# A change to a kernel

A Trainium2 kernel in raw Bass. Each change is traced through the code before it is run; then its result is given, and at the end why.

## The inputs

The reference program's inputs, by name, type and shape:

~~~text
L0_attn_query: float32 [16, 256, 128]
L0_attn_key: float32 [2, 256, 128]
L0_attn_value: float32 [2, 256, 128]
L0_attn_in_proj_weight: float32 [384, 128]
L0_attn_out_proj_weight: float32 [128, 128]
L0_ffn_router_w: float32 [8, 128]
L0_ffn_expert_fc: float32 [8, 128, 512]
L0_ffn_expert_proj: float32 [8, 128, 512]
L1_attn_key_in: float32 [8, 256, 128]
L1_attn_value: float32 [8, 256, 128]
L1_attn_qkv_w: float32 [384, 128]
L1_attn_qkv_b: float32 [384]
L1_attn_off_w: float32 [32, 128]
L1_attn_lin2_w: float32 [1, 32]
L1_attn_lin2_b: float32 [1]
L1_ffn_gate_w: float32 [8, 128]
L1_ffn_ln_w: float32 [128]
L1_ffn_ln_b: float32 [128]
L1_ffn_fc1s: float32 [8, 512, 128]
L1_ffn_b1s: float32 [8, 512]
L1_ffn_fc2s: float32 [8, 128, 512]
L1_ffn_b2s: float32 [8, 128]
~~~

## The kernel

This version passes the check below. Parts that the changes do not touch are left out, as marked.

~~~python
import concourse.bass as bass
from concourse import mybir
from contextlib import ExitStack
f32 = mybir.dt.float32
bf16 = mybir.dt.bfloat16
f16 = mybir.dt.float16
i32 = mybir.dt.int32
ALU = mybir.AluOpType
ACT = mybir.ActivationFunctionType
AX = mybir.AxisListType
D = 128
T = 256
NTOK = 4096
NB = NTOK // T
NT = NTOK // 128
H0 = 16
DH0 = D // H0
BIG = 1e30
MINUS_ONE_TWICE = -1.0058441162109375
EPS = 1e-5
class Seq:
    def __init__(self, j, k):
        self.n = 2 * j + k
        self.half = j + k // 2
        self.p = k % 2
class Quad:
    def __init__(self, j, k):
        self.n = 4 * j + k
        self.four = j + k // 4
        self.q, self.p = k % 4, k % 2
def later(s, n=2):
    return not (isinstance(s.n, int) and s.n < n)
class Steps:
    def __init__(self, eng, sem, seq, total):
        self.eng, self.sem, self.base, self.total, self.done = eng, sem, seq.n * total, total, 0
    def __call__(self, ins):
        self.done += 1
        assert self.done <= self.total
        ins.then_inc(self.sem, 1)
        self.eng.wait_ge(self.sem, self.base + self.done)
def hold(A, eng):
    eng.sem_inc(A["held"], 1)
def attention0(nc, A, x, xT_in, x1d, qkd, wqkvT, woT, wo_cols, routerT, logits, preload, NB=NB):
    ctx = ExitStack()
    with ctx:
        def sb(name, shape, dt=f32):
            return ctx.enter_context(nc.sbuf_tensor("a0_" + name, shape, dt))
        def sem(name):
            A["a0_sems"].append(ctx.enter_context(nc.semaphore("a0_" + name)))
            return A["a0_sems"][-1]
        ident, identb = A["ident"], A["identb"]
        HP = H0 // 2
        NQ = 5
        wq = sb("wq", [D, 3 * D])
        wc = sb("wc", [D, D])
        wr = sb("wr", [D, 8])
        wrc = sb("wrc", [D, 8])
        centre = sb("centre", [D, D])
        won = sb("won", [D, D + 8])
        maskA = sb("maskA", [128, 2, 128], bf16)
        xT = sb("xT", [D, NTOK])
        xall = sb("xall", [128, NT, D])
        hml = [sb(f"hml{p}", [128, 6, T], bf16) for p in range(2)]
        rest = sb("rest", [128, 2, T])
        va = [sb(f"va{q}", [128, 2 * HP, 64]) for q in range(3)]
        qs = [sb(f"qs{q}", [128, HP, T], bf16) for q in range(NQ)]
        ks = [sb(f"ks{q}", [128, HP, T], bf16) for q in range(NQ)]
        mx = [sb(f"mx{p}", [128, 2, 51]) for p in range(2)]
        mhi = [sb(f"mhi{p}", [2 * HP, 2, 128], bf16) for p in range(2)]
        mlo = [sb(f"mlo{p}", [2 * HP, 2, 128], bf16) for p in range(2)]
        pr = [sb(f"pr{u}", [128, 2, 4, 128]) for u in range(HP)]
        oT = sb("oT", [128, T])
        rc = sb("rc", [128, 2, 8])
        on = sb("on", [128, 2, 2, 8, DH0])
        onT = sb("onT", [D, T])
        y = sb("y", [128, 2, D])
        st, mv, ve = sb("st", [128, 2, 6]), sb("mv", [128, 2, 2]), sb("ve", [128, 2, 1])
        rs, nr = sb("rs", [128, 2, 1]), sb("nr", [128, 2, 1])
        x1 = [sb(f"x1_{p}", [128, 2, D]) for p in range(2)]
        psR = ctx.enter_context(nc.psum_tensor("a0_psR", [128, 6, 512], f32))
        psO = ctx.enter_context(nc.psum_tensor("a0_psO", [128, 512], f32))
        psM = ctx.enter_context(nc.psum_tensor("a0_psM", [128, 512], f32))
        CHUNKS = ((0, 1), (1, 4), (4, 10), (10, NB))
        chunk_of = [c for c, (lo, hi) in enumerate(CHUNKS) for _ in range(lo, hi)]
        w_in, r_in, wq_scaled, centred = sem("w_in"), sem("r_in"), sem("wq_scaled"), sem("centred")
        consts, filled, ks_set, va_set = sem("consts"), sem("filled"), sem("ks_set"), sem("va_set")
        xT_in_sem = [sem(f"xT_in{c}") for c in range(len(CHUNKS))]
        x_in = [sem(f"x_in{c}") for c in range(2)]
        hml_out = [sem(f"hml_out{p}") for p in range(2)]
        stack_in = [sem(f"stack_in{q}") for q in range(NQ)]
        rows_in = [sem(f"rows_in{q}") for q in range(NQ)]
        x1_out = [sem(f"x1_out{p}") for p in range(2)]
        (qk_ps, qk_high, qk_rest, qk_mid, qk_low, v_ps, v_sb, a_ps, a_max, m_sb, mT_ps, mhi_sb, mlo_sb, s_ps, probs, masked,
         pv_done, o_sb, otr_ps, rc_sb, on_sb, onT_ps, onT_sb, y_ps, y_sb, st_sb, mv_sb, ve_sb, rs_sb, nr_sb, x1_sb, lg_sb,
         pre_ps, pre_sb) = (sem(n) for n in (
             "qk_ps qk_high qk_rest qk_mid qk_low v_ps v_sb a_ps a_max m_sb mT_ps mhi_sb mlo_sb s_ps probs masked "
             "pv_done o_sb otr_ps rc_sb on_sb onT_ps onT_sb y_ps y_sb st_sb mv_sb ve_sb rs_sb nr_sb x1_sb lg_sb "
             "pre_ps pre_sb").split())
        block = ctx.enter_context(nc.Block())
        def batch(b):
            return b if 0 <= b < NB else None
        def stages(i):
            return [batch(i + ahead) for ahead in (4, 1, 0, -1, -2)]
        def max_unit(i, s):
            b = batch(i + 1 if s < 3 else i + 2)
            return None if b is None else (b, s + 5 if s < 3 else s - 3)
        STEPS = range(-4, NB + 2)
# ... lines 108 to 115 left out
        def banks(reader, unit):
            return 2 * (place[reader.num, unit] % 3)
        def wait_banks_free(pe, reader, unit):
            n = place[reader.num, unit]
            if n >= 3:
                by, (b, u) = taken[n - 3]
                pe.wait_ge(by, HP * b + u + 1)
        @block.sync
        def _(sp):
# ... lines 125 to 132 left out
            def load_stacks(b):
                p = b % 2
                for x in range(2):
                    row = 64 * x
                    for n in (3, 2, 1):
                        for dst, c, r0 in ((qs, 0, 0), (ks, 1, 3 - n)):
                            src = qkd[p][c, r0:r0 + n].rearrange("r (d h) t -> (r d) h t", h=H0)
                            sp.dma_start(dst[b % NQ][row:row + 8 * n], src[:, HP * x:HP * x + HP, :]
                                         ).then_inc(stack_in[b % NQ], 16)
                        row += 8 * n
            for i in STEPS:
                P, V, B, F, G = stages(i)
                if P is not None:
                    if P >= 2:
                        sp.wait_ge(stack_in[(P - 2) % NQ], 16 * 12 * ((P - 2) // NQ + 1))
                    sp.wait_ge(qk_high, P + 1)
                    sp.wait_ge(qk_low, P + 1)
                    sp.dma_start(qkd[P % 2].rearrange("c r f t -> f (c r) t"), hml[P % 2][:]).then_inc(hml_out[P % 2], 16)
                if V is not None:
                    for parts, ready, a in ((mhi, mhi_sb, 0), (mlo, mlo_sb, 1)):
                        sp.wait_ge(ready, V + 1)
                        for h in range(2):
                            r = 64 * h + 48 + a
                            sp.dma_start(qs[V % NQ][r:r + 1], parts[V % 2][:, h, :]
                                         ).then_inc(rows_in[V % NQ], 16)
                if G is not None:
                    sp.wait_ge(x1_sb, G + 1)
                    sp.dma_start(x1v[G], x1[G % 2][:]).then_inc(x1_out[G % 2], 16)
                if P is not None:
                    sp.wait_ge(hml_out[P % 2], 16 * (P // 2 + 1))
                    if P >= NQ:
                        sp.wait_ge(s_ps, HP * (P - NQ + 1))
                    else:
                        sp.wait_ge(ks_set, 1)
                    load_stacks(P)
                if i in (-3, -2):
                    lo, hi = CHUNKS[i + 5]
                    sp.dma_start(xT[:, T * lo:T * hi], xT_in[:, T * lo:T * hi]).then_inc(xT_in_sem[i + 5], 16)
                if i in (-1, 2):
                    c = 0 if i < 0 else 1
                    rows = slice(NT // 2 * c, NT // 2 * c + NT // 2)
                    sp.dma_start(xall[:, rows, :], x.rearrange("(n p) d -> p n d", p=128)[:, rows, :]).then_inc(x_in[c], 16)
                if 2 <= i < 2 + E8:
                    preload(sp, i - 2)
            for p in range(2):
                sp.wait_ge(x1_out[p], 16 * (NB // 2))
        @block.gpsimd
        def _(pool):
            g = nc.gpsimd
            for m in (ident, identb):
                g.memset(m[:], 0.0)
            g.memset(maskA[:], 0.0)
            g.memset(A["below"][:], 1.0).then_inc(filled, 1)
            pool.wait_ge(filled, 1)
            g.affine_select(out=identb[:], in_=identb[:], pattern=[[-1, 128]], compare_op=ALU.not_equal, fill=1.0,
                            base=0, channel_multiplier=1)
            g.affine_select(out=maskA[:], in_=maskA[:], pattern=[[0, 2], [-1, 128]], compare_op=ALU.is_ge,
                            fill=-BIG, base=0, channel_multiplier=1)
            g.affine_select(out=ident[:], in_=ident[:], pattern=[[-1, 128]], compare_op=ALU.not_equal, fill=1.0,
                            base=0, channel_multiplier=1).then_inc(consts, 1)
            for q in range(NQ):
                ins = g.memset(ks[q][:].rearrange("p u t -> p (u t)").bitcast(f32), MINUS_ONE_TWICE)
            ins.then_inc(ks_set, 1)
            def causal(b, u):
                pool.wait_ge(probs, HP * b + u + 1)
                diagonal = pr[u][:].rearrange("p x (k e) q -> p (x k) e q", e=2)[:, :, 0, :]
                g.affine_select(out=diagonal, in_=diagonal, pattern=[[0, 4], [1, 128]], compare_op=ALU.is_ge,
                                fill=0.0, base=0, channel_multiplier=-1).then_inc(masked, 1)
            for i in STEPS:
                P, V, B, F, G = stages(i)
                for s in range(HP):
                    if s == 2 and P is not None:
                        pool.wait_ge(qk_rest, P + 1)
                        g.tensor_copy(hml[P % 2][:, 1:5:3, :], rest[:]).then_inc(qk_mid, 1)
                        pool.wait_ge(qk_mid, P + 1)
                        g.tensor_tensor(hml[P % 2][:, 2, :], rest[:, 0, :], hml[P % 2][:, 1, :], ALU.subtract)
                        g.tensor_tensor(hml[P % 2][:, 3, :], rest[:, 1, :], hml[P % 2][:, 4, :], ALU.subtract
                                        ).then_inc(qk_low, 1)
                    if B is not None:
                        causal(B, s)
                    if s == 2 and G is not None:
                        pool.wait_ge(ve_sb, G + 1)
                        if G >= 1:
                            pool.wait_ge(x1_sb, G)
                        g.tensor_tensor(rs[:], ve[:], A["mhalf"][:, 0:2], ALU.pow).then_inc(rs_sb, 1)
                        pool.wait_ge(rs_sb, G + 1)
                        for t in range(2):
                            ins = g.tensor_scalar(nr[:, t, :], mv[:, t, 0:1], -1.0, rs[:, t, :], ALU.mult, ALU.mult)
                        ins.then_inc(nr_sb, 1)
                if i == -3:
                    for q in range(3):
                        ins = g.memset(va[q][:], 0.0)
                    ins.then_inc(va_set, 1)
                    pool.wait_ge(va_set, 1)
                    for q in range(3):
                        ins = g.memset(va[q][:].rearrange("p n (x r) -> p n x r", x=2)[:, :, :, DH0], 1.0)
                    ins.then_inc(va_set, 1)
                if i == -2:
                    g.affine_select(out=A["below"][:], in_=A["below"][:], pattern=[[1, 128]], compare_op=ALU.is_gt,
                                    fill=0.0, base=0, channel_multiplier=-1)
                    g.memset(A["mhalf"][:], -0.5)
                    g.memset(A["zero"][:], 0.0)
                    g.memset(A["ones"][:], 1.0)
                    g.memset(A["onesb"][:], 1.0).then_inc(A["consts"], 1)
                    pool.wait_ge(A["consts"], 1)
        @block.tensor
        def _(pe):
            mm = nc.tensor.matmul
            pe.wait_ge(wq_scaled, 1)
            def half(x, n):
                return slice(64 * x, 64 * x + n)
            def router_weights():
                pe.wait_ge(centred, 1)
                pe.wait_ge(r_in, 48)
                mm(psO[:, 0:8], centre[:], wr[:], start=True, stop=True).then_inc(pre_ps, 1)
                pe.wait_ge(pre_sb, 1)
                mm(psO[:, 8:16], wc[:], wrc[:], start=True, stop=True).then_inc(pre_ps, 1)
            def max_mask(b, u):
                if u == 0:
                    pe.wait_ge(consts, 1)
                    pe.wait_ge(stack_in[b % NQ], 16 * 12 * (b // NQ + 1))
                wait_banks_free(pe, a_max, (b, u))
                r = banks(a_max, (b, u))
                for x in range(2):
                    mm(psR[:, r + x, 128:384], identb[:], maskA[:], start=True, stop=True)
            def max_scores(b, u):
                r, q, k = banks(a_max, (b, u)), qs[b % NQ], ks[b % NQ]
                for x in range(2):
                    mm(psR[:, r + x, T:384], q[half(x, 48), u, 0:128], k[half(x, 48), u, 0:128], start=False, stop=True,
                       skip_group_check=True, tile_position=(64 * x, 0))
                for x in range(2):
                    last = mm(psR[:, r + x, 0:T], q[half(x, 48), u, 128:T], k[half(x, 48), u, :], start=False, stop=True,
                              skip_group_check=True, tile_position=(64 * x, 0))
                last.then_inc(a_ps, 1)
            def exp_scores(b, u):
                if u == 0:
                    pe.wait_ge(rows_in[b % NQ], 64 * (b // NQ + 1))
                wait_banks_free(pe, probs, (b, u))
                r, q, k = banks(probs, (b, u)), qs[b % NQ], ks[b % NQ]
                for x in range(2):
                    mm(psR[:, r + x, 0:T], k[half(x, 50), u, 0:128], q[half(x, 50), u, :], start=True, stop=True,
                       tile_position=(64 * x, 0))
                for x in range(2):
                    last = mm(psR[:, r + x, T:384], k[half(x, 50), u, 128:T], q[half(x, 50), u, 128:T], start=True, stop=True,
                              tile_position=(64 * x, 0))
                last.then_inc(s_ps, 1)
            def weigh_values(b, g, x):
                for c in range(4):
                    u = 4 * g + c
                    mm(psO[32 * c:32 * c + 32, 0:T], va[b % 3][:, u, 16 * x:16 * x + 32],
                       pr[u][:, x, 0:2, :].rearrange("p k q -> p (k q)"), start=(x == 0), stop=True,
                       skip_group_check=True, tile_position=(0, 32 * c))
                for c in range(4):
                    u = 4 * g + c
                    last = mm(psO[32 * c:32 * c + 32, 128:T], va[b % 3][:, HP + u, 16 * x:16 * x + 32], pr[u][:, x, 2, :],
                              start=False, stop=True, skip_group_check=True, tile_position=(0, 32 * c))
                if x == 1:
                    last.then_inc(pv_done, 1)
            def tr(out, in_):
                return nc.tensor.transpose(out, in_, ident[:])
            def o_transpose(b, g):
                pe.wait_ge(o_sb, 2 * b + g + 1)
                for t in range(2):
                    last = tr(psO[:, 128 * t:128 * t + 128], oT[:, 128 * t:128 * t + 128])
                last.then_inc(otr_ps, 1)
            def out_project(b, t):
                tokens = slice(128 * t, 128 * t + 128)
                o = psM[:, 256 * t:256 * t + D + 8]
                mm(o[:, D:D + 8], xT[:, T * b + 128 * t:T * b + 128 * t + 128], wrc[:], start=True, stop=True)
                return mm(o, onT[:, tokens], won[:], start=False, stop=True, skip_group_check=True)
            for i in STEPS:
                P, V, B, F, G = stages(i)
# ... lines 305 to 378 left out
        def _(act):
# ... lines 380 to 382 left out
            def router_weights():
                act.wait_ge(pre_ps, 1)
                a.copy(wrc[:], psO[:, 0:8]).then_inc(pre_sb, 1)
                act.wait_ge(pre_ps, 2)
                a.copy(won[:, D:D + 8], psO[:, 8:16]).then_inc(pre_sb, 1)
            def values(b, g):
                act.wait_ge(pv_done, 2 * b + g + 1)
                if 2 * b + g >= 1:
                    act.wait_ge(otr_ps, 2 * b + g)
                a.copy(oT[:], psO[:, 0:T]).then_inc(o_sb, 1)
            for i in STEPS:
                P, V, B, F, G = stages(i)
                if i == -1:
                    router_weights()
                for s in range(HP):
# ... lines 398 to 424 left out
                    if B is not None:
# ... lines 426 to 428 left out
                        r = banks(probs, (B, s))
                        a.activation(pr[s][:, :, 0:3, :].rearrange("p x k q -> p x (k q)"), psR[:, r:r + 2, 0:384], ACT.Exp
                                     ).then_inc(probs, 1)
                    if s == 5 and G is not None:
# ... lines 433 to 440 left out
        def _(dve):
            v = nc.vector
            def normalise(b, g):
                dve.wait_ge(otr_ps, 2 * b + g + 1)
                o = psO[:, 0:T].rearrange("p (t n r) -> p t n r", t=2, r=16)
                v.reciprocal(rc[:], o[:, :, :, DH0]).then_inc(rc_sb, 1)
                dve.wait_ge(rc_sb, 2 * b + g + 1)
                if g == 0 and b >= 1:
                    dve.wait_ge(onT_ps, b)
                v.tensor_tensor(on[:, :, g], o[:, :, :, 0:DH0], rc[:].unsqueeze(3).broadcast_to([128, 2, 8, DH0]), ALU.mult
                                ).then_inc(on_sb, 1)
            def residual(b):
                dve.wait_ge(y_ps, b + 1)
                dve.wait_ge(x_in[2 * b // NB], 16)
                if b >= 1:
                    dve.wait_ge(x1_sb, b)
                o = psM[:].rearrange("p (t c) -> p t c", t=2)
                v.tensor_tensor(y[:], o[:, :, 0:D], xall[:, 2 * b:2 * b + 2, :], ALU.add).then_inc(y_sb, 1)
                v.tensor_copy(logits[:, 2 * b:2 * b + 2, :], o[:, :, D:D + 8]).then_inc(lg_sb, 1)
# ... lines 460 to 472 left out
            for i in STEPS:
                P, V, B, F, G = stages(i)
# ... lines 475 to 477 left out
                for s in range(HP):
# ... lines 479 to 504 left out
                    if m:
# ... lines 506 to 508 left out
                        if u == 0 and b >= 2:
                            dve.wait_ge(mT_ps, b - 1)
                        v.tensor_reduce(mx[b % 2][:, :, 2 * u:2 * u + 35:17], psR[:, r:r + 2, 0:384].rearrange("p x (k c) -> p x k c", c=128),
                                        AX.X, ALU.max).then_inc(a_max, 1)
E8 = 8
NS = NTOK // 128 + E8
F0 = 512
def rank_tokens(nc, pe, ps, ones, below, hot, done, start_wait=None):
    mm = nc.tensor.matmul
    for t in range(NT):
        n = NT - t
        src = hot[:, t, :].unsqueeze(1).broadcast_to([128, n, E8])
        last = mm(ps[:, t + 1:NT + 1, :], ones[:], src, start=(t == 0), stop=True, skip_group_check=True)
    mm(ps[:, 0:NT, :], below[:], hot[:], start=False, stop=True, skip_group_check=True).then_inc(done, 1)
def route0(nc, A, logits, slot, tile_expert, source):
    ctx = ExitStack()
    with ctx:
        def sb(name, shape, dt=f32):
            return ctx.enter_context(nc.sbuf_tensor("r0_" + name, shape, dt))
        def sem(name):
            return ctx.enter_context(nc.semaphore("r0_" + name))
        top = sb("top", [128, NT, 1])
        same = sb("same", [128, NT, E8])
# ... lines 532 to 537 left out
        ends = sb("ends", [128, E8])
        base = sb("base", [128, 1, E8])
        place = sb("place", [128, NT, E8])
        slotf = sb("slotf", [128, NT, 1])
# ... lines 542 to 549 left out
        psL = ctx.enter_context(nc.psum_tensor("r0_psL", [128, 512], f32))
        ps = ctx.enter_context(nc.psum_tensor("r0_ps", [128, 512], f32))
# ... lines 552 to 556 left out
        def _(pool):
            g = nc.gpsimd
            g.iota(eid[:], pattern=[[0, NT], [1, E8]], base=-E8, channel_multiplier=0,
                   allow_small_or_imprecise_dtypes=True)
            g.iota(tid[:], pattern=[[1, NS], [0, E8]], base=0, channel_multiplier=0,
                   allow_small_or_imprecise_dtypes=True).then_inc(iotas, 1)
            g.iota(lane[:], pattern=[[1, 128]], base=0, channel_multiplier=0, allow_small_or_imprecise_dtypes=True)
            g.iota(which[:], pattern=[[1, NS]], base=0, channel_multiplier=0, allow_small_or_imprecise_dtypes=True)
            g.iota(number[:], pattern=[[128, NT]], base=-NTOK // 2, channel_multiplier=1,
                   allow_small_or_imprecise_dtypes=True).then_inc(iotas_late, 1)
            for s in A["a0_sems"]:
                pool.sem_clear(s)
        @block.tensor
        def _(pe):
            pe.wait_ge(hot_sb, 1)
            rank_tokens(nc, pe, rank, A["onesb"], A["below"], hot, ranked)
            for t in range(NT):
                if t % 4 == 0:
                    pe.wait_ge(one_hot, t // 4 + 1)
                last = nc.tensor.matmul(psL[:, 0:NS], in_tile[:, t, :], of_tile[:, t, :], start=(t == 0), stop=(t == NT - 1))
            last.then_inc(listed, 1)
        @block.vector
        def _(dve):
            v = nc.vector
            n = [0]
            def link(ins):
                n[0] += 1
                ins.then_inc(step, 1)
                dve.wait_ge(step, n[0])
# ... lines 586 to 598 left out
            link(v.tensor_tensor_scan(ends[:], A["ones"][:, 0:E8], tiles[:], 0.0, ALU.mult, ALU.add))
            link(v.tensor_tensor(base[:, 0, :], ends[:], tiles[:], ALU.subtract))
            link(v.scalar_tensor_tensor(place[:], base[:].broadcast_to(full), 128.0, rank[:, 0:NT, :], ALU.mult, ALU.add))
            link(v.tensor_tensor(place[:], place[:], hot[:], ALU.mult))
            link(v.tensor_reduce(slotf[:], place[:], AX.X, ALU.add))
# ... lines 604 to 612 left out
            for t in range(NT):
                ins = v.tensor_scalar(in_tile[:, t, :], lane[:], innerf[:, t:t + 1], number[:, t:t + 1], ALU.is_equal, ALU.mult)
                if t % 4 == 3:
                    ins.then_inc(one_hot, 1)
            link(v.tensor_tensor(past[:], tid[:], ends[:].unsqueeze(1).broadcast_to([128, NS, E8]), ALU.is_ge))
            link(v.tensor_reduce(texp[:], past[:], AX.X, ALU.add))
            link(v.tensor_scalar(tile_expert[:], texp[:, :, 0], float(E8 - 1), None, ALU.min))
            dve.wait_ge(listed, 1)
            v.tensor_scalar(source[:], psL[:, 0:NS], float(NTOK // 2), None, ALU.add)
def experts0(nc, A, x1d, ys, fc, pj, tile_expert, source, early):
    ctx = ExitStack()
    with ctx:
        def sb(name, shape, dt=f32):
            return ctx.enter_context(nc.sbuf_tensor("e0_" + name, shape, dt))
        def sem(name):
            return ctx.enter_context(nc.semaphore("e0_" + name))
# ... lines 629 to 634 left out
        psX = [ctx.enter_context(nc.psum_tensor(f"e0_psX{p}", [128, 512], f32)) for p in range(2)]
        psH = [ctx.enter_context(nc.psum_tensor(f"e0_psH{p}", [128, 512], f32)) for p in range(2)]
        psY = [ctx.enter_context(nc.psum_tensor(f"e0_psY{p}", [128, 512], f32)) for p in range(2)]
# ... lines 638 to 642 left out
        def tiles(eng, body):
            for k in range(4):
                body(Quad(0, k))
            with eng.Fori(1, NS // 4) as j:
                for k in range(4):
                    body(Quad(j, k))
        @block.sync
        def _(sp):
            yv = ys.rearrange("(s p) d -> s p d", p=128)
            def store(s):
                sp.wait_ge(y_sb, s.n + 1)
                sp.dma_start(yv[s.n], yt[s.q][:]).then_inc(y_out[s.q], 16)
            tiles(sp, store)
            for q in range(4):
                sp.wait_ge(y_out[q], 16 * (NS // 4))
        @block.gpsimd
        def _(pool):
            for n in range(NS):
                if n >= 4:
                    pool.wait_ge(xT_ps, n - 3)
                pool.indirect_dma_start(xt[n % 4][:], None, x1d, bass.IndirectOffsetOnAxis(ap=source[:, n:n + 1], axis=0)
                                        ).then_inc(x_in[n % 4], 16)
# ... lines 665 to 667 left out
            def transpose(s):
                pe.wait_ge(x_in[s.q], 16 * (s.four + 1))
                if later(s):
                    pe.wait_ge(xT_sb, s.n - 1)
                nc.tensor.transpose(psX[s.p][:, 0:128], xt[s.q][:], A["ident"][:]).then_inc(xT_ps, 1)
            def up(s):
                pe.wait_ge(xT_sb, s.n + 1)
                pe.wait_ge(w1_sb, s.n + 1)
                if later(s):
                    pe.wait_ge(relu_sb, s.n - 1)
                for c in range(4):
                    last = mm(psH[s.p][:, 128 * c:128 * c + 128], w1[s.q][:, 128 * c:128 * c + 128], xT[s.p][:],
                              start=True, stop=True)
                last.then_inc(h_ps, 1)
            pe.wait_ge(early, 32 * E8)
            def down(s):
                e = pe.value_load(tile_expert[0:1, bass.ds(s.n, 1)], min_val=0, max_val=E8 - 1)
                pe.wait_ge(h_sb, s.n + 1)
                if later(s):
                    pe.wait_ge(y_sb, s.n - 1)
                for c in range(4):
                    last = mm(psY[s.p][:, 0:D], hT[s.p][:, c, :], pj[:, bass.ds(e, 1), c, :].rearrange("p o d -> p (o d)"),
                              start=(c == 0), stop=(c == 3))
                last.then_inc(y_ps, 1)
# ... lines 692 to 694 left out
            def round(j, last=False):
                for k in range(4):
                    if not last or k < 2:
                        transpose(Quad(j, k + 2))
                    if not last or k < 3:
                        up(Quad(j, k + 1))
                    down(Quad(j, k))
# ... lines 702 to 707 left out
            def copy_x(s):
                act.wait_ge(xT_ps, s.n + 1)
                if later(s):
                    act.wait_ge(h_ps, s.n - 1)
                nc.scalar.copy(xT[s.p][:], psX[s.p][:, 0:128]).then_inc(xT_sb, 1)
            def relu(s):
                act.wait_ge(h_ps, s.n + 1)
                if later(s):
                    act.wait_ge(h_sb, s.n - 1)
                nc.scalar.activation(hr[s.p][:], psH[s.p][:], ACT.Relu).then_inc(relu_sb, 1)
            def out(s):
                act.wait_ge(y_ps, s.n + 1)
                if later(s, 4):
                    act.wait_ge(y_out[s.q], 16 * s.four)
                nc.scalar.copy(yt[s.q][:], psY[s.p][:, 0:D]).then_inc(y_sb, 1)
# ... lines 723 to 725 left out
            def round(j, last=False):
                for k in range(4):
                    if not last or k < 2:
                        copy_x(Quad(j, k + 2))
                    if not last or k < 3:
                        relu(Quad(j, k + 1))
                    out(Quad(j, k))
# ... lines 733 to 738 left out
            def weights(s):
                e = dve.value_load(tile_expert[0:1, bass.ds(s.n, 1)], min_val=0, max_val=E8 - 1)
                if later(s, 4):
                    dve.wait_ge(h_ps, s.n - 3)
                nc.vector.tensor_copy(w1[s.q][:], fc[:, bass.ds(e, 1), :].rearrange("p o f -> p (o f)")).then_inc(w1_sb, 1)
            def square(s):
                dve.wait_ge(relu_sb, s.n + 1)
                if later(s):
                    dve.wait_ge(y_ps, s.n - 1)
                r = hr[s.p][:]
                nc.vector.tensor_tensor(hT[s.p][:].rearrange("p c t -> p (c t)"), r, r, ALU.mult).then_inc(h_sb, 1)
# ... lines 750 to 752 left out
            def round(j, last=False):
                for k in range(4):
                    if not last or k < 2:
                        weights(Quad(j, k + 2))
                    square(Quad(j, k))
# ... lines 758 to 763 left out
WINDOWS = [4, 16, 64, 32]
FAR = 1e9
W1 = T + 128
def attention1(nc, A, x1d, ys, slot, wqkvT, qkvb_col, qkvb_row, off, lin2T, lin2b, gateT, x3d, acc, logits, NB=NB):
    ctx = ExitStack()
    with ctx:
        def sb(name, shape, dt=f32):
            return ctx.enter_context(nc.sbuf_tensor("a1_" + name, shape, dt))
        def sem(name):
            return ctx.enter_context(nc.semaphore("a1_" + name))
        def psum(name, shape):
            return ctx.enter_context(nc.psum_tensor("a1_" + name, shape, f32))
        ident = A["ident"]
        DG = D + E8
# ... lines 778 to 815 left out
        ZC = 400
# ... lines 817 to 829 left out
        def stages(i):
            return [b if 0 <= b < NB else None for b in (i + 5, i + 4, i + 3, i + 2, i + 2, i + 1, i, i - 1, i - 2)]
        STEPS = range(-5, NB + 2)
        @block.sync
        def _(sp):
# ... lines 835 to 841 left out
            for i in STEPS:
                L, N, P, V, K, M, E, F, X = stages(i)
# ... lines 844 to 854 left out
        def _(pool):
            g = nc.gpsimd
            def load(b):
                if b >= 2:
                    pool.wait_ge(z_sb, b - 1)
                for t in range(2):
                    pool.indirect_dma_start(yg[b % 2][:, t, :], None, ys, bass.IndirectOffsetOnAxis(
                        ap=slot[:, 2 * b + t:2 * b + t + 1], axis=0)).then_inc(y_in[b % 2], 16)
            load(0)
            g.iota(dif[:, 0:T], pattern=[[1, T]], base=0, channel_multiplier=-1, allow_small_or_imprecise_dtypes=True)
            g.iota(dif[:, T:W1], pattern=[[1, 128]], base=0, channel_multiplier=-1, allow_small_or_imprecise_dtypes=True)
            for p in range(2):
                g.memset(nm[p][:], 0.0)
# ... lines 868 to 870 left out
            pool.wait_ge(filled, 1)
            g.affine_select(out=dif[:, 0:T], in_=dif[:, 0:T], pattern=[[1, T]], compare_op=ALU.is_ge, fill=FAR,
                            base=0, channel_multiplier=-1)
            g.affine_select(out=dif[:, T:W1], in_=dif[:, T:W1], pattern=[[1, 128]], compare_op=ALU.is_ge, fill=FAR,
                            base=0, channel_multiplier=-1).then_inc(consts, 1)
            def scale_and_shift(ve, mv, rs, nr, step, b, done):
                g.tensor_tensor(rs[:], ve[:], A["mhalf"][:, 0:2], ALU.pow).then_inc(step, 1)
                pool.wait_ge(step, b + 1)
                for t in range(2):
                    ins = g.tensor_scalar(nr[:, t, :], mv[:, t, 0:1], -1.0, rs[:, t, :], ALU.mult, ALU.mult)
                ins.then_inc(done, 1)
            for i in STEPS:
                L, N, P, V, K, M, E, F, X = stages(i)
# ... lines 884 to 918 left out
        def _(pe):
            mm = nc.tensor.matmul
            pe.wait_ge(w_in, 16 * 8)
            mm(psZ[:, 0:1], wof[:], wl[:], start=True, stop=True, tile_position=(0, 0)).then_inc(pre_ps, 1)
            pe.wait_ge(consts_dve, 1)
            mm(psZ[:, 8:16], centre[:], wg[:], start=True, stop=True).then_inc(pre_ps, 1)
            pe.wait_ge(pre_sb, 2)
            mm(psZ[:, 16:24], bcol[:, 2:3].broadcast_to([128, 128]), wgc[:], start=True, stop=True).then_inc(pre_ps, 1)
            pe.wait_ge(pre_sb, 3)
            def rows(h):
                return slice(32 * h, 32 * h + 32)
            def scores_for_max(b):
                pe.wait_ge(mask_sb, b + 1)
# ... lines 932 to 937 left out
                for h in range(H1):
                    mm(psS[:, h, T:W1], q[rows(h), 128:T], k[rows(h), 128:T], start=False, stop=True,
                       skip_group_check=True, tile_position=(32 * h, 0))
                for h in range(H1):
                    last = mm(psS[:, h, 0:T], q[rows(h), 0:128], k[rows(h), :], start=False, stop=True,
                              skip_group_check=True, tile_position=(32 * h, 0))
                last.then_inc(a_ps, 1)
            def scores(b):
                q, k, m = qT[b % 4], kT[b % 4], nmT[b % 2]
                for h in range(H1):
# ... lines 948 to 952 left out
                    for c in range(3):
                        cols = slice(128 * c, 128 * c + 128)
                        mm(psS[:, h, cols], mk[b % 3][:, h, cols], far[:], start=(c == 0), stop=True, skip_group_check=True)
                pe.wait_ge(nmT_sb, b + 1)
                for h in range(H1):
                    mm(psS[:, h, 0:T], minus[0][rows(h), :], m[rows(h), :].unsqueeze(1).broadcast_to([32, 2, 128]),
                       start=False, stop=True, skip_group_check=True, tile_position=(32 * h, 0))
                for h in range(H1):
                    mm(psS[:, h, T:W1], minus[1][rows(h), :], m[rows(h), :], start=False, stop=True, skip_group_check=True,
                       tile_position=(32 * h, 0))
                for h in range(H1):
                    mm(psS[:, h, 0:128], k[rows(h), 0:128], q[rows(h), 0:128], start=False, stop=True,
                       skip_group_check=True, tile_position=(32 * h, 0))
                for h in range(H1):
                    last = mm(psS[:, h, 128:W1], k[rows(h), 128:T], q[rows(h), :], start=False, stop=True,
                              skip_group_check=True, tile_position=(32 * h, 0))
                last.then_inc(s_ps, 1)
            def weigh_values(b):
# ... lines 971 to 975 left out
                for h in range(H1):
                    mm(psO[rows(h), 0:T], va[b % 5][:, 1, rows(h)], p[:, h, 128:W1], start=True, stop=True,
                       tile_position=(0, 32 * h))
                for h in range(H1):
                    mm(psO[rows(h), 0:128], va[b % 5][:, 0, rows(h)], p[:, h, 0:128], start=False, stop=True,
                       skip_group_check=True, tile_position=(0, 32 * h))
                for h in range(H1):
                    mm(psO[rows(h), T:2 * T], A["ones"][:, 0:32], p[:, h, 128:W1], start=False, stop=True,
                       skip_group_check=True, tile_position=(0, 32 * h))
                for h in range(H1):
                    last = mm(psO[rows(h), T:T + 128], A["ones"][:, 0:32], p[:, h, 0:128], start=False, stop=True,
                              skip_group_check=True, tile_position=(0, 32 * h))
                last.then_inc(pv_done, 1)
            for i in STEPS:
                L, N, P, V, K, M, E, F, X = stages(i)
# ... lines 991 to 1028 left out
        def _(act):
# ... lines 1030 to 1041 left out
            for i in STEPS:
                L, N, P, V, K, M, E, F, X = stages(i)
# ... lines 1044 to 1093 left out
        def _(dve):
            v = nc.vector
            v.tensor_scalar(centre[:], ident[:], 1.0 / D, None, ALU.subtract)
            v.tensor_scalar(far[:], ident[:], -BIG, None, ALU.mult)
            v.tensor_copy(idg[:, 0:D], ident[:])
            v.tensor_reduce(lead[0][:], ident[:, 0:128:32], AX.X, ALU.add)
# ... lines 1100 to 1104 left out
            def norm(b, src, st, mv, ve, step, var):
                for t in range(2):
                    ins = v.bn_stats(st[:, t, :], src[:, t, :])
                ins.then_inc(step, 1)
                dve.wait_ge(step, 2 * b + 1)
                for t in range(2):
                    ins = v.bn_aggr(mv[:, t, :], st[:, t, :])
                ins.then_inc(step, 1)
                dve.wait_ge(step, 2 * b + 2)
                v.tensor_scalar(ve[:], mv[:, :, 1:2], EPS, None, ALU.add).then_inc(var, 1)
            dve.wait_ge(consts, 1)
            for i in STEPS:
                L, N, P, V, K, M, E, F, X = stages(i)
# ... lines 1118 to 1166 left out
CAP = NTOK // E8
SEG = 128 // E8
F1 = 4 * D
def choose1(nc, A, logits, scored, ids):
    ctx = ExitStack()
    f16 = mybir.dt.float16
    BITS, WAYS = 30, 3
    ROUNDS = BITS // 2
    NM, NN, HALFTOK = 16, 32, NTOK // 2
    CHUNK = 8
    with ctx:
        def sb(name, shape, dt=f32):
            return ctx.enter_context(nc.sbuf_tensor("c1_" + name, shape, dt))
        def sem(name):
            return ctx.enter_context(nc.semaphore("c1_" + name))
        def psum(name):
            return ctx.enter_context(nc.psum_tensor("c1_" + name, [128, 512], f32))
# ... lines 1184 to 1221 left out
        def _(sp):
            sp.wait_ge(p_sb, 1)
            sp.dma_start(scored.rearrange("(t p) e -> p t e", p=128), pb[:]).then_inc(pb_out, 16)
            sp.wait_ge(pb_out, 16)
        @block.gpsimd
        def _(pool):
            g = nc.gpsimd
            for r in range(ROUNDS):
                for j in range(WAYS):
                    ins = g.memset(bits[:, r, j:j + 1], (j + 1) << (BITS - 2 - 2 * r))
                if r == 0:
# ... lines 1233 to 1235 left out
                    gv = group[:].rearrange("p (e s) -> p e s", s=SEG)
                    g.affine_select(out=gv, in_=gv, pattern=[[-SEG, E8], [0, SEG]], compare_op=ALU.is_ge, fill=0.0,
                                    base=0, channel_multiplier=1).then_inc(filled, 1)
                    pool.wait_ge(filled, 2)
                    g.affine_select(out=gv, in_=gv, pattern=[[SEG, E8], [0, SEG]], compare_op=ALU.is_ge, fill=0.0,
                                    base=SEG - 1, channel_multiplier=-1).then_inc(consts, 1)
            ins.then_inc(consts, 1)
            g.affine_select(out=lead[:], in_=lead[:], pattern=[[-SEG, E8]], compare_op=ALU.is_equal, fill=0.0,
                            base=0, channel_multiplier=1)
            g.memset(first[:], 1.0)
            g.memset(group8[:], 1.0).then_inc(filled, 1)
            pool.wait_ge(filled, 3)
            g.memset(first[:].rearrange("p (r t) -> p r t", t=NT)[:, :, 0:1], 0.0)
            gv = group8[:].rearrange("p (e s) -> p e s", s=8)
            g.affine_select(out=gv, in_=gv, pattern=[[-8, NM], [0, 8]], compare_op=ALU.is_ge, fill=0.0,
                            base=0, channel_multiplier=1).then_inc(filled, 1)
            pool.wait_ge(filled, 4)
            g.affine_select(out=gv, in_=gv, pattern=[[8, NM], [0, 8]], compare_op=ALU.is_ge, fill=0.0,
                            base=7, channel_multiplier=-1)
            g.memset(place[:], 0.0)
            g.iota(iotam[:], pattern=[[1, NM], [0, E8]], base=0, channel_multiplier=0, allow_small_or_imprecise_dtypes=True)
            g.iota(iotan[:], pattern=[[1, NN], [0, E8]], base=0, channel_multiplier=0, allow_small_or_imprecise_dtypes=True)
            g.iota(token[:], pattern=[[128, NT], [0, NM * E8]], base=-HALFTOK, channel_multiplier=1,
                   allow_small_or_imprecise_dtypes=True).then_inc(filled, 1)
            pool.wait_ge(filled, 5)
# ... lines 1261 to 1265 left out
        def _(act):
            act.wait_ge(step, 2)
            nc.scalar.activation(pb[:], pb[:], ACT.Exp).then_inc(p_exp, 1)
# ... lines 1269 to 1299 left out
        def _(dve):
            v = nc.vector
            n = [0]
            def link(ins):
                n[0] += 1
                ins.then_inc(step, 1)
                dve.wait_ge(step, n[0])
# ... lines 1307 to 1322 left out
            for r in range(ROUNDS):
                old, new = best[r % 2], best[(r + 1) % 2]
                dve.wait_ge(cand_sb, r + 1)
                for j in range(WAYS):
                    ins = v.tensor_scalar(ge[:, j, :], sc[:], cand[:, j:j + 1].bitcast(f32), 0.0, ALU.is_ge, ALU.add,
                                          accum_out=cnt[:, j:j + 1])
                ins.then_inc(c_sb, 1)
# ... lines 1330 to 1366 left out
            for c in range(NT // CHUNK):
                ts = slice(CHUNK * c, CHUNK * c + CHUNK)
                fullm, fulln = [128, CHUNK, NM, E8], [128, CHUNK, NN, E8]
                v.tensor_tensor(hotm[:, ts], iotam[:].unsqueeze(1).broadcast_to(fullm),
# ... lines 1371 to 1384 left out
def experts1(nc, A, tab, acc, ids, fc1T, b1c, fc2T, b2r, lnw, lnb):
    ctx = ExitStack()
    R = D + E8
    C = CAP // 128
    with ctx:
        def sb(name, shape, dt=f32):
            return ctx.enter_context(nc.sbuf_tensor("e1_" + name, shape, dt))
        def sem(name):
            return ctx.enter_context(nc.semaphore("e1_" + name))
        def psum(name):
            return ctx.enter_context(nc.psum_tensor("e1_" + name, [128, 512], f32))
# ... lines 1396 to 1418 left out
        def iterations(eng, body, last=True):
            body(None, Seq(0, 0))
            body(Seq(0, 0), Seq(0, 1))
            body(Seq(0, 1), Seq(0, 2))
            with eng.Fori(1, E8 // 2 - 1) as j:
                for k in range(2):
                    body(Seq(j, k), Seq(j, k + 1))
            body(Seq(0, E8 - 2), Seq(0, E8 - 1))
            body(Seq(0, E8 - 1), None)
        @block.sync
        def _(sp):
            sp.dma_start(lw[:], lnw).then_inc(c_in, 16)
            sp.dma_start(lb[:], lnb).then_inc(c_in, 16)
            def body(s, n):
                if n:
                    if later(n):
                        sp.wait_ge(y_ps, n.n - 1)
                    for dst, src in ((w1, fc1T), (w2, fc2T), (b1, b1c), (b2, b2r)):
                        sp.dma_start(dst[n.p][:], src[n.n]).then_inc(w_in[n.p], 16)
            iterations(sp, body)
        @block.gpsimd
        def _(pool):
            def gather(m):
                if later(m):
                    pool.wait_ge(yn_sb, m.n - 1)
                    pool.wait_ge(x_in[m.p], 16 * C * m.half)
                nc.gpsimd.tensor_copy(ixg[m.p][:], ids[:, bass.ds(C * m.n, C)]).then_inc(ixg_sb, 1)
                pool.wait_ge(ixg_sb, m.n + 1)
                hold(A, pool)
                for a in range(C):
                    pool.indirect_dma_start(xg[m.p][:, a, :], None, tab,
                                            bass.IndirectOffsetOnAxis(ap=ixg[m.p][:, a:a + 1], axis=0)
                                            ).then_inc(x_in[m.p], 16)
# ... lines 1452 to 1536 left out
        def _(pe):
            mm = nc.tensor.matmul
            def body(s, n):
# ... lines 1540 to 1554 left out
                if s:
# ... lines 1556 to 1558 left out
                    for a in range(C):
                        o = psY[s.p][:, D * a:D * a + D]
                        for c in range(4):
                            mm(o, hT[s.p][:, c, 128 * a:128 * a + 128], w2[s.p][:, c, :], start=(c == 0), stop=False)
                        last = mm(o, A["ones"][0:1, :], b2[s.p][:], start=False, stop=True, tile_position=(0, 0))
                    last.then_inc(y_ps, 1)
            iterations(pe, body)
def finish(nc, A, acc, out):
    ctx = ExitStack()
    G = 4
    NG = NT // G
    with ctx:
        def sb(name, shape, dt=f32):
            return ctx.enter_context(nc.sbuf_tensor("fn_" + name, shape, dt))
        def sem(name):
            return ctx.enter_context(nc.semaphore("fn_" + name))
# ... lines 1575 to 1585 left out
        def _(sp):
            for g in range(NG):
                sp.dma_start(x[g][:], av[g]).then_inc(x_in[g], 16)
            for g in range(NG):
                sp.wait_ge(o_sb, g + 1)
                sp.dma_start(ov[g], o[g][:]).then_inc(stored, 16)
            sp.wait_ge(stored, 16 * NG)
        @block.gpsimd
        def _(pool):
            for g in range(NG):
                pool.wait_ge(ve_sb, g + 1)
                nc.gpsimd.tensor_tensor(rs[:, g, :], ve[:, g, :], A["mhalf"][:, 0:G, 0], ALU.pow).then_inc(rs_sb, 1)
        @block.scalar
        def _(act):
            for g in range(NG):
                act.wait_ge(nr_sb, g + 1)
                for t in range(G):
                    ins = nc.scalar.activation(o[g][:, t, :], x[g][:, t, :], ACT.Identity, bias=nr[:, g, t:t + 1],
                                               scale=rs[:, g, t:t + 1])
                ins.then_inc(o_sb, 1)
# ... lines 1606 to 1608 left out
            def moments(g):
                dve.wait_ge(x_in[g], 16)
                for t in range(G):
                    ins = v.bn_stats(st[:, g, t, :], x[g][:, t, :])
                ins.then_inc(st_sb, 1)
                dve.wait_ge(st_sb, g + 1)
                for t in range(G):
                    ins = v.bn_aggr(mv[:, g, t, :], st[:, g, t, :])
                ins.then_inc(mv_sb, 1)
                dve.wait_ge(mv_sb, g + 1)
                v.tensor_scalar(ve[:, g, :], mv[:, g, :, 1], EPS / 4, None, ALU.add).then_inc(ve_sb, 1)
            def shift(g):
                dve.wait_ge(rs_sb, g + 1)
                v.scalar_tensor_tensor(nr[:, g, :], mv[:, g, :, 0], -1.0, rs[:, g, :], ALU.mult, ALU.mult).then_inc(nr_sb, 1)
# ... lines 1623 to 1627 left out
def build(nc, x, xT, qkv0, wo0, wo0c, router, fc, pj, qkv1, b1col, b1row, off, lin2, lin2b, gate, lnw, lnb, fc1, b1s, fc2, b2s, out):
    ctx = ExitStack()
    with ctx:
        def sb(name, shape, dt=f32):
            return ctx.enter_context(nc.sbuf_tensor(name, shape, dt))
        def sem(name):
            return ctx.enter_context(nc.semaphore(name))
        def dram(name, shape, dt=f32):
            return nc.dram_tensor(name, shape, dt).ap()
        A = {"ident": sb("ident", [128, 128]), "identb": sb("identb", [128, 128], bf16),
# ... lines 1638 to 1650 left out
        def preload(sp, e):
            sp.dma_start(fcs[:, e], fc[:, e]).then_inc(early, 16)
            sp.dma_start(pjs[:, e], pj[:, e]).then_inc(early, 16)
# ... lines 1654 to 1661 left out
def kernel(**inputs):
# ... lines 1663 to 1665 left out
    def a(name):
        return np.asarray(inputs[name])
    w0 = a("L0_attn_in_proj_weight").T
    def by_dim(w):
        return w.reshape(D, H0, DH0).transpose(0, 2, 1).reshape(D, D)
    def by_pair(w):
        return w.reshape(2, 2, 4, DH0, D).transpose(1, 2, 0, 3, 4).reshape(D, D)
# ... lines 1673 to 1697 left out
    args = [nc.dram_tensor(n, v.shape, mybir.dt.from_np(v.dtype), kind="ExternalInput").ap() for n, v in arrays.items()]
    out = nc.dram_tensor("out_x", (NTOK, D), f32, kind="ExternalOutput").ap()
# ... lines 1700 to 1703 left out
~~~

## The check

Each version is built for the chip and then run in the instruction-level simulator with its race detector on. The run must end, and the outputs must be finite and agree with the reference within bounds. A version can fail by a data race, a semaphore race, a deadlock, NaN or inf, wrong values, a read of memory that it has not written, or a refusal by the build. The simulator fills memory that was never written with NaN and refuses most reads of bytes that still belong to an earlier tile.

## Change 1, to the kernel above

~~~diff
--- before.py
+++ after.py
@@ -57,7 +57,7 @@
         wrc = sb("wrc", [D, 8])
         centre = sb("centre", [D, D])
         won = sb("won", [D, D + 8])
-        maskA = sb("maskA", [128, 2, 128], bf16)
+        maskQ = sb("maskQ", [128, 2, 2, 128], bf16)
         xT = sb("xT", [D, NTOK])
         xall = sb("xall", [128, NT, D])
         hml = [sb(f"hml{p}", [128, 6, T], bf16) for p in range(2)]
@@ -181,13 +181,16 @@
             g = nc.gpsimd
             for m in (ident, identb):
                 g.memset(m[:], 0.0)
-            g.memset(maskA[:], 0.0)
+            g.memset(maskQ[:], 0.0)
             g.memset(A["below"][:], 1.0).then_inc(filled, 1)
             pool.wait_ge(filled, 1)
             g.affine_select(out=identb[:], in_=identb[:], pattern=[[-1, 128]], compare_op=ALU.not_equal, fill=1.0,
                             base=0, channel_multiplier=1)
-            g.affine_select(out=maskA[:], in_=maskA[:], pattern=[[0, 2], [-1, 128]], compare_op=ALU.is_ge,
-                            fill=-BIG, base=0, channel_multiplier=1)
+            for x in range(2):
+                for part in range(2):
+                    m = maskQ[64 * x:64 * x + 64, part]
+                    g.affine_select(out=m, in_=m, pattern=[[0, 2], [-1, 128]], compare_op=ALU.is_ge,
+                                    fill=-BIG, base=64 * part, channel_multiplier=1)
             g.affine_select(out=ident[:], in_=ident[:], pattern=[[-1, 128]], compare_op=ALU.not_equal, fill=1.0,
                             base=0, channel_multiplier=1).then_inc(consts, 1)
             for q in range(NQ):
@@ -254,7 +257,10 @@
                 wait_banks_free(pe, a_max, (b, u))
                 r = banks(a_max, (b, u))
                 for x in range(2):
-                    mm(psR[:, r + x, 128:384], identb[:], maskA[:], start=True, stop=True)
+                    for part in range(2):
+                        rows = slice(64 * x, 64 * x + 64)
+                        mm(psR[64 * part:64 * part + 64, r + x, 128:384], identb[rows, rows], maskQ[rows, part],
+                           start=True, stop=True, tile_position=(64 * x, 64 * part))
             def max_scores(b, u):
                 r, q, k = banks(a_max, (b, u)), qs[b % NQ], ks[b % NQ]
                 for x in range(2):
~~~

### Trace

1. The diff, hunk by hunk.
- Hunk 1: `maskA` [128, 2, 128] bf16 becomes `maskQ` [128, 2, 2, 128] bf16, 512 B more per partition.
- Hunk 2: the Pool memset covers `maskQ[:]`. One `affine_select` becomes four, on `maskQ[64x:64x+64, part]` with `base=64 * part`. Semaphores `filled` and `consts` stand around them.
- Hunk 3: in `max_mask`, two full-array matmuls become four 64×64 tiles, writing `psR[64*part:64*part+64, r+x, 128:384]` from `identb[rows, rows]` and `maskQ[rows, part]`, with `tile_position=(64*x, 64*part)`.

2. Space and old name. The growth is 512 B per partition; the total cannot be formed from the printed lines. The three printed uses of `maskA` are all replaced in the diff.

3. Are all bytes of `maskQ` written before they are read? `g.memset(maskQ[:], 0.0)` covers the whole tensor and precedes the memset that carries `.then_inc(filled, 1)`. `pool.wait_ge(filled, 1)` stands before the selects. The four selects cover (x, part) = (0,0), (0,1), (1,0), (1,1), disjoint regions, so no select reads what another wrote. Operands are SBUF, starting at partition 0 or 64 with 64 partitions; `m` has shape [64, 2, 128], matching the two pattern entries `[[0, 2], [-1, 128]]`.

4. Are the selects ordered before the PE read? `consts` is incremented by the `ident` select issued after them, and `max_mask` holds `pe.wait_ge(consts, 1)` at `u == 0`. The Trainium skill (GPSIMD Engine Reference) states that an instruction completes when all eight cores are done and each core takes instructions in turn. The `ident` select spans 128 partitions, so every core has finished its share of the mask selects when `consts` reaches 1. The wait orders the read.

5. Mask values. The old mask kept 0 where `p - j >= 0` and wrote `-BIG` elsewhere, and the identity matmul gave out[p, k, j] = mask[p, k, j]. The new matmul gives out[64*part + i] = maskQ[64x + i, part], since `identb[rows, rows]` is the 64×64 identity for both x (diagonal block 0:64 or 64:128). The required value is 0 where `64*part + i - j >= 0`. The select computes `64*part + channel - j`. With the channel counted from the operand's first partition, channel = i:
- x=0, part=0, i=0: keeps j ≤ 0, as row 0 of the old mask.
- x=0, part=1, i=10: keeps j ≤ 74, as row 74.
- x=1, part=1, i=63: keeps j ≤ 127, as row 127.

6. What if the channel were the absolute partition, 64 + i for x=1? The Trainium skill does not say for `affine_select`. In that case head half x=1 would take its maximum over up to 64 further keys. This mask feeds only the maximum path: `psR` is reduced into `mx`, and the shift enters the scores through rows `64*h + 48 + a` of `qs`. The true causal mask is applied in `causal` on `pr`, and `normalise` divides by the column that `va[..., DH0] = 1.0` sums. A larger maximum cancels in that quotient, unless the extra scores exceed the visible ones by enough to underflow `Exp`. Under either reading the values stay the same within rounding for ordinary scores.

7. Matmul legality. For each (x, part): lhsT [K=64, M=64] starts at partition 64x, rhs [64, 2, 128] starts at 64x with 256 contiguous columns, out is [64, 256] fp32 at partition 64*part inside one bank. The Trainium skill (TensorE: Matmul & The Clock Gate) requires the tile row to equal the operands' start partition and the tile column the output's start partition. `(64*x, 64*part)` meets both for all four tiles. Both operands are bf16.

8. Banks by hand. `banks` returns 0, 2 or 4. For r=0 the issue order is: row tile 0 → bank 0 partitions 0:64, row tile 0 → bank 0 partitions 64:128, row tile 64 → bank 1 partitions 0:64, row tile 64 → bank 1 partitions 64:128. For r=2 the banks are 2, 2, 3, 3; for r=4 they are 4, 4, 5, 5. Do two row tiles write one bank? The Trainium skill (PSUM — Partial Sum Buffer) forbids that, and allows different column tiles in one bank on disjoint partitions. Bank `r + x` is written only from row `64 * x`, so the rule holds among the four.

9. Neighbours after. `max_scores` accumulates into `psR[:, r + x, ...]` with `tile_position=(64 * x, 0)`, K=48, from the same row strip as the mask matmul of that bank. Bank r is fed from rows 0:64 only and bank r+1 from rows 64:128 only, across both functions. Matmuls start and complete in program order, so mask precedes scores.

10. Neighbours before. The bank pair's last user was three units earlier, also written with row `64 * x` into `r + x` by `max_scores` or `exp_scores`. `wait_banks_free(pe, a_max, (b, u))` precedes the four matmuls and waits for `HP * b + u + 1` on that unit's reader, `a_max` or `probs`, so the DVE or ACT read has ended. The call order of `max_mask`, `max_scores` and the `psO`/`psM` matmuls lies in lines left out; the new matmuls write only `psR`.

11. Written-bits. Each `start=True` clears its bank only on the quadrants it writes. part=0 clears quadrants 0–1 and sets columns 128:384; part=1 clears quadrants 2–3 and leaves quadrants 0–1 alone. After both, the bank has bits set on 128:384 and clear on 0:128 for all partitions, the state the old single matmul left. Then `T:384` accumulates onto mask k=1, `0:T` overwrites 0:128 and accumulates onto mask k=0 at 128:256. The reduce reads 0:384, every column written.

12. Group flags. Each mask matmul opens and closes its own group (`start=True, stop=True`) on disjoint partitions, and the following matmuls carry `skip_group_check=True`. No semaphore count changes: `a_ps` stays on the last score matmul, `consts` is incremented once, and no wait was removed. `-BIG` times identity zeros gives finite sums.

13. Weighing. No fault follows from the printed lines. The riskiest new access is the pair of `start=True` writes into one bank from two column tiles, beside the other row tile's writes. It is closed by the output `psR[64 * part:64 * part + 64, r + x, 128:384]`, which gives each row tile its own bank and each column tile its own quadrants. Smaller open points are the channel origin of step 6 and the unformed space total. The forecast is a pass.

Verdict before the run: it passes the check (chance of passing: 80 in 100).

### Result

The version failed with a data race.

~~~text
RaceCondition: Serialization hazard (Pool instruction with Q7 core 4 reading SBUF partitions 64-79 then Pool instruction with Q7 core 0 reading SBUF partitions 64-79): the earlier instruction is Pool instruction #10 and engine Pool is only synchronized with Pool instructions through #8 when the current instruction issues; two Q7 cores both reading, or both writing, the same 16 SBUF partitions at the same time can corrupt data and hang the Pool engine (seen on trn2 hardware). Make the Pool engine wait for the earlier instruction's completion before it issues the current one.
Earlier instruction:
I-501 :  PL TensorScalarAffineSelect out=[dt.bfloat16@identb_set:[[128, 128], [1, 128]]] in=[R[Pool_val_1065353216_502], dt.bfloat16@identb_set:[[128, 128], [1, 128]]] base=0 pattern=[[-1, 128]] channel_multiplier=1 compare_op=AluOpType.not_equal fill_value=nan 
Current instruction:
I-510 :  PL TensorScalarAffineSelect out=[dt.bfloat16@a0_maskQ_set+32768:[[512, 64], [1, 256]]] in=[R[Pool_val_-246811958_511], dt.bfloat16@a0_maskQ_set+32768:[[512, 64], [1, 256]]] base=0 pattern=[[0, 2], [-1, 128]] channel_multiplier=1 compare_op=AluOpType.is_ge fill_value=nan 
~~~

## Trying a fix

Earlier instruction #10 is the `identb` select over 128 partitions, so core 4 serves 64-79. The current one is the select on `maskQ` at offset 32768, stride 512: partition 64, x=1, part=0. Its cores count from that start, so core 0 also serves 64-79. `pool.wait_ge(filled, 1)` covers only through #8; nothing later waits. The change's `m = maskQ[64 * x:64 * x + 64, part]` set this off; the old select spanned all partitions. The same slip follows the loop: in the `ident` select cores 4-7 take partitions that cores 0-3 serve for x=1. A repair needs one completion wait on each side of the loop. Putting the first increment on the 128-partition `identb` select itself waits for the named instruction; the x=0 selects share the full-width mapping.

~~~diff
--- before.py
+++ after.py
@@ -186,10 +186,13 @@
             pool.wait_ge(filled, 1)
             g.affine_select(out=identb[:], in_=identb[:], pattern=[[-1, 128]], compare_op=ALU.not_equal, fill=1.0,
-                            base=0, channel_multiplier=1)
+                            base=0, channel_multiplier=1).then_inc(filled, 1)
+            pool.wait_ge(filled, 2)
             for x in range(2):
                 for part in range(2):
                     m = maskQ[64 * x:64 * x + 64, part]
-                    g.affine_select(out=m, in_=m, pattern=[[0, 2], [-1, 128]], compare_op=ALU.is_ge,
-                                    fill=-BIG, base=64 * part, channel_multiplier=1)
+                    ins = g.affine_select(out=m, in_=m, pattern=[[0, 2], [-1, 128]], compare_op=ALU.is_ge,
+                                          fill=-BIG, base=64 * part, channel_multiplier=1)
+            ins.then_inc(filled, 1)
+            pool.wait_ge(filled, 3)
             g.affine_select(out=ident[:], in_=ident[:], pattern=[[-1, 128]], compare_op=ALU.not_equal, fill=1.0,
                             base=0, channel_multiplier=1).then_inc(consts, 1)
~~~

Both changes of core mapping now sit behind a completed Pool instruction: `filled` reaches 2 before the mask selects and 3 before the `ident` select. Inside the loop each partition keeps one core. `consts` still reaches 1 after all selects, and no space is added. Any left-out wait on `filled` for at least 1 stays safe. The remaining risk is the 64x64 tiled matmuls, which the first fault may have hidden. A pass is likely. Chance of passing: 85 in 100.

The patched version passed the check.

The run confirms that the patch closes the reported race, and that the tiled matmuls pass; it was not a chip run. Of the two waits, the one for `filled` at 2 stands between the two instructions that the message names; the one for 3 guards the `ident` select, which the message does not name. The patch cures the fault. It gives up the overlap of the x=0 selects with the `identb` select. The wait before `ident` was not tested alone. "A repair needs one completion wait on each side of the loop" is too strong: selects that all start at partition 0 would need neither.

## Why change 1 failed

The deciding rule comes from the message: two Q7 cores must not both read, or both write, the same 16 partitions at once, even in different tensors. In the passing kernel the `maskA` select also followed the `identb` select without a wait, and the `ident` select followed it in turn, but all three began at partition 0, so the cores matched.

The message reports corruption and hangs seen on trn2. No chip run is shown here.

The trace in hindsight. Step 3 stopped short, with two lines that are true as far as they go: "disjoint regions, so no select reads what another wrote" and "Operands are SBUF, starting at partition 0 or 64 with 64 partitions". It tested overlap by bytes only and did not ask which cores serve a Pool operand that starts at partition 64. No step compared the cores of the new selects with those of their Pool neighbours, the `identb` select before and the `ident` select after.

Step 4 cited the page that warns that consecutive Pool instructions are no barrier between cores, yet applied it only to `consts`. Step 13's "No fault follows from the printed lines" was therefore wrong, and it ranked the PSUM tiles as the riskiest access; the same tiles and banks stand in the patched version. Step 6's question on the channel origin is not settled by the pass alone: the x=1 selects still start at partition 64, and that step expects the same outputs under either reading.

To carry over. When a change gives a GpSimd instruction an SBUF operand whose start partition differs from that of a Pool instruction near it, compare it with the Pool instructions around it that no Pool wait separates from it, before and after: a shifted start can put a different Q7 core on the same 16 partitions, whatever the tensors. Look for a completion wait between them, for a common start partition, or for partitions that the two do not share, as with the x=0 and x=1 selects.
